# A change to a kernel

A Trainium2 kernel in raw Bass for eight cores. Each change is traced through the code before it is run; then its result is given, and at the end why.

## The inputs

From the reference program:

~~~python
kernel_name = 'mk_macaron_d1_jaxref_r4_af1aa5'
~~~

The reference program's inputs, by name, type and shape, before any split over the cores:

~~~text
L0_attn_x: float32 [16, 1024, 256]
L0_attn_norm_w: float32 [256]
L0_attn_w_in: float32 [256, 1024]
L0_attn_conv_w: float32 [512, 1, 4]
L0_attn_conv_b: float32 [512]
L0_attn_w_x: float32 [512, 48]
L0_attn_w_dt: float32 [16, 512]
L0_attn_b_dt: float32 [512]
L0_attn_A_log: float32 [512, 16]
L0_attn_D: float32 [512]
L0_attn_w_out: float32 [512, 256]
L0_ffn_w_gate: float32 [704, 256]
L0_ffn_w_up: float32 [704, 256]
L0_ffn_w_down: float32 [256, 704]
~~~

## The kernel

This version passes the check below. Parts that the changes do not touch are left out, as marked.

~~~python
import numpy as np
import concourse.bass as bass
from concourse import mybir
from contextlib import ExitStack
F32 = mybir.dt.float32
ALU = mybir.AluOpType
ACT = mybir.ActivationFunctionType
AX = mybir.AxisListType
P = 128
CORES = 8
SEQS, L, D = 2, 1024, 256
UT = 512
NU = SEQS * L // UT
PER_SEQ = L // UT
UK = UT // P
DI, NS, TAPS = 512, 16, 4
RANK = 16
FF = 704
BLK = 16
KD = D // P
ND = DI // P
FK = -(-FF // P)
BANK = 512
# ... lines 24 to 30 stand in the diff
TO_STEP = float(2 ** 22)
LEAST = 1.25 * TO_STEP
SIXTH_UP = float(np.float32((1.0 / 6.0) * (1.0 + 2.0 ** -22)))
UNSCALE = (1.0 / (6.0 * SIXTH_UP)) ** 2
TINY = 1e-12
ROW_B, ROW_C, ROW_DT = 0, NS, 2 * NS
ROWS = 3 * NS
FFN1, MIX, FFN2 = range(3)
# ... lines 39 to 45 stand in the diff
          ("PE", "ACT"): 197, ("PE", "DVE"): 197, ("PE", "PE"): 0, ("PE", "POOL"): 272, ("PE", "SP"): 200,
          ("POOL", "ACT"): 100, ("POOL", "DVE"): 167, ("POOL", "PE"): 200, ("POOL", "POOL"): 102, ("POOL", "SP"): 67,
          ("SP", "ACT"): 100, ("SP", "DVE"): 100, ("SP", "PE"): 100, ("SP", "POOL"): 100, ("SP", "SP"): 50}
CARRY_GROUPS = [range(0, NS // 2), range(NS // 2, NS)]
GROUPS = {(which, u): [range(UK)] for which in (FFN1, MIX, FFN2) for u in range(NU)}
GROUPS[MIX, 0] = [range(k, k + 1) for k in range(UK)]
GROUPS[FFN2, NU - 1] = [range(0, UK // 2), range(UK // 2, UK)]
BY_SCALAR = [(which, u) for which, u in GROUPS if u > 0 and which != FFN2 or u + 1 < NU and which == FFN2]
CHUNK = FF // 2
CHUNKS = FF // CHUNK
GU_PIECES = [(c, up) for c in range(CHUNKS) for up in range(2)]
GU_END = len(GU_PIECES) - 1
DOWN_PIECES = [(0, FK // 2), (FK // 2, FK)]
WEIGHTS = {"gate": [(0, BANK // P), (BANK // P, FK)], "up": [(0, BANK // P), (BANK // P, FK)], "down": [(0, D // P)]}
# ... lines 60 to 65 left out
def schedule():
    steps, last_of, on_port = {}, {}, set()
    def step(engine, ns, name, *args, after=(), follows=(), kind=None, lag=0):
        key = (engine, name, *args)
        if engine == "POOL" and name not in ("load", "add_up") or engine == "DVE" and (name in PORT_STEPS or PORT_PARTS.intersection(args)):
            on_port.add(key)
        kind = (engine, name, kind)
        before = {k: HOP_NS[k[0], engine] for k in after if not any(isinstance(n, int) and n < 0 for n in k)}
        if kind in last_of:
            before.setdefault(last_of[kind], 0)
        for k in follows:
# ... lines 77 to 83 stand in the diff
                          (("up", 1), 1100, 7000), (("down", 0), 550, 10000), ((1,), 550, 12000), ((2,), 550, 13500),
                          ((3,), 550, 15000), (("small",), 17500, 5500)):
        step("SP", ns, "load", *part, lag=lag)
    step("POOL", 1500, "load")
    for n, (w, tiles) in enumerate(WEIGHTS.items()):
        last_of_before = [("DVE", "weight", v, len(WEIGHTS[v]) - 1, "subtract") for v in list(WEIGHTS)[:n][-1:]]
        share = lambda ns, p: 70 + ns * (tiles[p][1] - tiles[p][0]) * (FF if w == "down" else D) // (FK * D)
        before = {p: [("SP", "load", w, p)] for p in range(len(tiles))}
        for part, ns in (("largest", 1600), ("scale", 50), ("inverse", 600), ("divide", 1600)):
# ... lines 93 to 119 left out
    for i, (which, u, k) in enumerate(TILES):
# ... lines 121 to 138 left out
        step("PE", 221, "x_turn", i, after=[("POOL", "x_step", i, "rescale"), ("PE", "gate_up", i - 1, GU_END),
                                            ("DVE", "ffn_out", i - 3)] + [("ACT", "weight", "gate", 1, "place")] * (i == 0))
        step("ACT", 312, "x_turn", i, after=[("PE", "x_turn", i)])
        def h_step(engine, ns, part, *after, chunk=None):
            step(engine, ns, "h_step", i, part, *(() if chunk is None else (chunk,)), kind=part, after=after)
        for piece, (c, up) in enumerate(GU_PIECES):
            last = ("up" if up else "silu", c - 1) if c else ("up" if up else "silu", CHUNKS - 1)
# ... lines 146 to 153 stand in the diff
        h_step("DVE", 350, "inverse", h("scale"))
        h_step("DVE", 800, "divide", h("inverse"), ("PE", "h_turn_rest", i - 2))
        h_step("ACT", 718, "size", h("divide"))
        h_step("DVE", 800, "add", ("ACT", "h_step", i, "size"))
        h_step("DVE", 800, "subtract", h("add"))
        h_step("POOL", 1386, "rescale", h("subtract"))
        step("PE", 434, "h_turn", i, after=[("POOL", "h_step", i, "rescale"), ("ACT", "x_turn", min(i + 2, NTILES - 1)),
# ... lines 161 to 164 left out
        for piece in range(len(DOWN_PIECES)):
# ... lines 166 to 170 left out
    def use(name, *args, parts, readers, bank=MIX_BANK, also=()):
        free_no, free = last_on.get(bank, (0, ("ACT", "weight", "down", 0, "place")))
        uses[(name, *args)] = (len(uses), free_no, bank)
        tensors = [("PE", name, *args, p) for p in range(len(parts))]
        for p, (ns, after) in enumerate(parts):
            step("PE", ns, name, *args, p, after=[*after, free], follows=tensors[:p][-1:] or last_use[:1] * (last_use[0] is not None))
        before = tensors[-1]
        for engine, ns in readers:
            same = engine == readers[-1][0] == last_use[1][0]
            step(engine, ns, name, *args, after=[before, *also], follows=last_use[1:] * same)
            before = (engine, name, *args)
        last_on[bank] = len(uses), before
        last_use[:] = tensors[-1], before
    def mixer_start(u):
# ... lines 185 to 212 left out
        use("turn_c", u, parts=[(150, [("ACT", "project_x", u), ("ACT", "term", NS * (u - 1) - 1, UK - 1)])],
            readers=[("ACT", 160)], bank=next_bank())
        for d in range(ND):
            use("project_dt", u, d, parts=[(856, [("ACT", "project_x", u), ("ACT", "term", NS * (u - 1) - 1, UK - 1)])],
                readers=[("ACT", 1190)], bank=next_bank())
# ... lines 218 to 238 left out
        if u == 0:
            banks[:] = [MIX_BANK, *TURNED]
        for d in range(ND):
            use("skip", u, d, parts=[(940, [])], readers=[("ACT", 527)], bank=next_bank(), also=[("POOL", "add_up", NS * u - NTERM)])
        step("SP", 100, "skip_out", u, after=[("ACT", "skip", u, ND - 1)], lag=4000)
    sp = lambda u, k: ("DVE" if u == 0 or k == 0 else "POOL", "softplus", u, k)
    product = lambda u, half=1: ("DVE", "delta_u", u, half) if u == 0 else ("POOL", "delta_u", u)
# ... lines 246 to 252 stand in the diff
                readers=[("DVE", 600)], bank=bank)
        if u + 1 < NU:
            for d in range(ND):
                gate(d)
                gated(d)
        else:
            for d in range(ND):
                gate(d)
            banks = [*TURNED, *DECAY_BANKS, MIX_BANK]
            for d in range(ND):
                gated(d, banks[d % len(banks)])
        for k2 in range(UK // 2):
# ... lines 265 to 271 stand in the diff
            if n >= NB:
                fetch(m)
            for half in range(2):
                step("POOL", 2350, "feed", m, half, after=[("SP", "b_fetch", m), product(u, half), ("PE", "turn_h", m - NST, UK - 1)] +
                     [("ACT", "carry", m - NST)] * ((m - NST) // NS % PER_SEQ + 1 < PER_SEQ))
                if u % PER_SEQ:
                    step("POOL", 200, "carry_in", m, half, after=[("POOL", "feed", m, half),
                                                                 ("POOL", "first_state", u, [n in g for g in CARRY_GROUPS].index(True))])
            for half in range(2):
# ... lines 281 to 283 left out
                         after=[sp(u, half if u == 0 else 1), ("DVE", "scan", c // ND, c % ND * 2 // ND), ("DVE", "clear_first")])
                step("DVE", 2210, "scan", m, half, after=[("ACT", "decay", m, d), ("POOL", "carry_in" if u % PER_SEQ else "feed", m, half)])
            if u % PER_SEQ + 1 < PER_SEQ:
                step("ACT", 100, "carry", m, after=[("DVE", "scan", m, 1)])
            for k in range(UK):
                t = UK * m + k - len(TURNED)
                step("PE", 470, "turn_h", m, k, after=[("DVE", "scan", m, 1), ("ACT", "term", t // UK, t % UK)] + [("ACT", "skip", 0, ND - 1)] * (t < 0))
# ... lines 291 to 297 stand in the diff
        if u + 1 < NU:
            mixer_start(u + 1)
        mixer_end(u)
    nexts, needs = {k: [] for k in steps}, {k: [] for k in steps}
    for key, (_, _, before) in steps.items():
        for k, hop in before.items():
# ... lines 304 to 314 stand in the diff
        ready = lambda c: max(c[0], port_free) if c[2] in on_port else c[0]
        while len(starts) < len(steps):
            now, _, e = min((max(free[e], min(map(ready, w))), max(free[e], min(w)[0]), e) for e, w in waiting.items() if w)
            chosen = min((c for c in waiting[e] if ready(c) <= now + PATIENCE_NS), key=lambda c: c[1:])
# ... lines 319 to 325 stand in the diff
            for k, delay in nexts[key]:
                at[k] = max(at[k], free[e] + delay)
# ... lines 328 to 342 stand in the diff
    for name, *args in order:
        if name in parts:
            parts[name](*args)
def macaron_kernel(nc, x, norm_w, w_in, conv_w, conv_b, w_x, w_dt, b_dt, a_log, d_skip, w_out,
                   w_gate, w_up, w_down, out):
    with ExitStack() as ctx:
        sb = lambda name, shape, dt=F32: ctx.enter_context(nc.sbuf_tensor(name, shape, dt))
        tokens = sb("tokens", [P, NU * UK, D])
        xnT = sb("xnT", [P, 2, KD, UT])
        delta = sb("delta", [P, 2, ND, UT])
        du = sb("du", [P, 2, ND, UT])
        terms = sb("terms", [P, NTERM, UK, DI])
        csb = sb("csb", [P, 2, UK, 2 * NS])
        xl_xn_f = sb("xl_xn_f", [P, ND, UT])
        conv_in = sb("conv_in", [P, ND, TAPS - 1 + UT])
# ... lines 358 to 364 stand in the diff
        b_sb = sb("b_sb", [P, NB, UT])
        carry_sb = sb("carry_sb", [P, ND, NS])
        first_decay = sb("first_decay", [P, ND, NS])
        b_rows = nc.dram_tensor("b_rows", (NU, NS, UT), F32, kind="Internal").ap()
# ... lines 369 to 375 stand in the diff
        hqT = sb("hqT", [P, FK, P])
        XB, HB = D // BLK, FF // BLK
        x_scale, x_inv, x_abs = sb("x_scale", [P, 2, XB]), sb("x_inv", [P, XB]), sb("x_abs", [P, XB])
        h_scale, h_abs = sb("h_scale", [P, 2, HB]), sb("h_abs", [P, HB])
        wgu = sb("wgu", [P, KD, 2 * FF])
        wd = sb("wd", [P, FK, D])
        win = sb("win", [P, KD, 2 * DI])
# ... lines 383 to 402 left out
        gate_bank, up_bank, b3 = bank(0), bank(1), bank(3)
        decay = bank(DECAY_BANKS[0], NDEC).rearrange("p (b t) -> p b t", t=BANK)
        names = """x_in_0 x_in_1 x_in_2 x_in_3 stored loaded gate_in_0 gate_in_1 up_in_0 up_in_1 down_in_0 rows_cleared ident_done
# ... lines 406 to 409 left out
            term_done skipped added_0 added_1 y_in tanh_z_done
            x_normed xq_step x_scaled x_size x_rounded xq_done xqT_ps xqT_sb gate_done gu_done tanh_g_done silu_done h_done h_step
            h_scaled h_size h_rounded hq_done hqT_ps hqT_sb down_ps ffn_done""".split()
        S = {n: ctx.enter_context(nc.semaphore(n)) for n in names}
        V, A, G, T = nc.vector, nc.scalar, nc.gpsimd, nc.tensor
        flat = lambda ap: ap.rearrange("p a b -> p (a b)")
        unit = lambda u: tokens[:, u * UK:(u + 1) * UK, :]
# ... lines 417 to 423 stand in the diff
        rest = FF - n_full * P
        FG, FD = FK * D, D // P * FF
        raws = {"gate": flat(delta[:, 0])[:, 0:FG], "up": flat(du[:, 0])[:, 0:FG], "down": terms.rearrange("p n k d -> p (n k d)")[:, 0:FD]}
        w_tile = lambda name, i: raws[name][:, i * D:(i + 1) * D]
        mag_w = flat(state[:, 0])[:, 0:FG]
        WB = FG // BLK
        abs_w, scale_w, inv_w = ({name: flat(state[:, 1])[:, (3 * n + k) * WB:(3 * n + k + 1) * WB] for k, name in enumerate(raws)}
                                 for n in range(3))
        GU_W = {"gate": (0, 0, 0.5 * UNSCALE), "up": (4, FF, UNSCALE)}
        DOWN_AT = 4
        def grid_ops(src, dst, mag, absmax, scale, inv, n):
            return dict(
# ... lines 436 to 439 left out
                add=lambda: V.scalar_tensor_tensor(dst, mag, LEAST, dst, ALU.max, ALU.add),
                subtract=lambda: V.scalar_tensor_tensor(dst, mag, LEAST, dst, ALU.max, ALU.subtract),
            )
        order, uses = schedule()
# ... lines 444 to 454 left out
        def norm_no(which, u, k):
            before = [w for w in GROUPS if norm_of(w[0]) == norm_of(which) and w < (which, u)]
            return sum(len(GROUPS[w]) for w in before) + [k in group for group in GROUPS[which, u]].index(True)
        def stats_no(which, u, group):
            before = [w for w in GROUPS if norm_of(w[0]) == norm_of(which) and w not in BY_SCALAR and w < (which, u)]
# ... lines 460 to 466 left out
        freed = lambda *use: (S["bank_free"], uses[use][0] + 1)
        mix_bank = lambda *use: bank(uses[use][2])
        SP_RESTS = 3
        delta_no = lambda u, half=1: half + 1 if u == 0 else u + 2
# ... lines 471 to 486 left out
        with nc.Block() as block:
            @block.sync
            def _(sp):
                def load(what, piece=None):
                    def feed_forward(name, w):
                        first, end = WEIGHTS[name][piece]
                        full = min(end, n_full)
                        sp.dma_start(raws[name][:, first * D:full * D].rearrange("p (i k) -> p i k", k=D),
                                     w[first * P:full * P, :].rearrange("(i p) k -> p i k", p=P))\
                            .then_inc(S[f"{name}_in_{piece}"], 16)
                        if end > n_full:
                            sp.dma_start(w_tile(name, n_full)[0:rest, :], w[n_full * P:FF, :])\
                                .then_inc(S[f"{name}_in_{piece}"], 16)
                    def tokens_in(u):
                        b, at = u // PER_SEQ, u % PER_SEQ * UT
# ... lines 502 to 524 left out
                def b_out(u):
                    sp.wait_ge(*freed("project_x", u))
                    sp.dma_start(b_rows[u], xd[ROW_B:ROW_B + NS, :]).then_inc(S["b_out"], 16)
                def b_fetch(m):
                    if m % NS == 0:
                        sp.wait_ge(S["b_out"], 16 * (m // NS + 1))
                    if m >= NB:
                        sp.wait_ge(S["drive_done"], 2 * (m - NB + 1))
                    sp.dma_start(b_sb[:, m % NB, :], b_rows[m // NS, m % NS].partition_broadcast(P))\
                        .then_inc(b_in(m)[0], 16)
                def ffn_out(i):
                    which, u, k = TILES[i]
                    if which == FFN2:
                        sp.wait_ge(S["ffn_done"], i + 1)
                        b, at = u // PER_SEQ, u % PER_SEQ * UT + k * P
                        sp.dma_start(out[b, at:at + P, :], unit(u)[:, k, :]).then_inc(S["stored"], 16)
                def skip_out(u):
                    sp.wait_ge(*freed("skip", u, ND - 1))
                    sp.dma_start(y_rows[u, 0], flat(terms[:, TERMS * u % NTERM])).then_inc(S["skipped"], 16)
                def y_in(u):
                    sp.wait_ge(S["delta_done"], delta_no(min(u + 1, NU - 1)))
# ... lines 546 to 549 left out
                sp.wait_ge(S["stored"], 16 * NU * UK)
            @block.gpsimd
            def _(g):
# ... lines 553 to 562 left out
                def weight(name, p, part):
                    if part == "rescale":
                        g.wait_ge(S["weights_q"], piece_steps[name, p, "subtract"])
# ... lines 566 to 568 left out
                def stats(which, u, group):
                    k = GROUPS[which, u][group]
                    no, of, k = norm_no(which, u, k[0]), norm_of(which), slice(k[0], k[-1] + 1)
                    mean, variance = mv[:, which, u, k, 0], mv[:, which, u, k, 1]
                    if (which, u) in BY_SCALAR:
                        g.wait_ge(S["stat_sums"], sums_no[which, u, group, 1])
                        G.tensor_scalar(variance, variance, 1.0 / D, LN_EPS, ALU.mult, ALU.add)\
                            .then_inc(S["rstd_done_" + of], 1)
                    else:
                        g.wait_ge(S["stats_done_" + of], stats_no(which, u, group) + 1)
                        G.tensor_scalar(mean, mean, -1.0, None, ALU.mult)
                        G.tensor_scalar(variance, variance, LN_EPS, None, ALU.add)\
                            .then_inc(S["rstd_done_" + of], 1)
                    g.wait_ge(S["rstd_done_" + of], 3 * no + 1)
                    G.tensor_tensor(rstd[:, which, u, k], variance, m_half[:, k], ALU.pow)\
                        .then_inc(S["rstd_done_" + of], 1)
                    g.wait_ge(S["rstd_done_" + of], 3 * no + 2)
                    G.tensor_tensor(mean, mean, rstd[:, which, u, k], ALU.mult)\
                        .then_inc(S["rstd_done_" + of], 1)
# ... lines 588 to 595 left out
                def keep_resid(u):
                    g.wait_ge(S["xl_done"], UK * (u + 1))
                    G.tensor_tensor(unit(u), unit(u), xl, ALU.add).then_inc(S["resid_done"], 1)
                def softplus(u, k):
                    if k == 1 and u:
                        g.wait_ge(S["sp_step"], 2 * u)
                        G.tensor_tensor(ln_sb[:, :, :], e_sb, ln_sb[:, :, :], ALU.subtract).then_inc(S["sp_rest"], 1)
# ... lines 603 to 605 left out
                def delta_u(u, half=None):
                    if u == 0:
                        return
                    g.wait_ge(S["delta_done"], delta_no(u))
                    g.wait_ge(S["u_done"], ND * (u + 1))
                    G.tensor_tensor(du[:, u % 2], delta[:, u % 2], u_act[:, :, :], ALU.mult).then_inc(S["du_done"], 1)
                def feed(m, half):
                    u, of = m // NS, slice(half * ND // 2, (half + 1) * ND // 2)
                    g.wait_ge(S["du_done"], delta_no(u, half))
                    if half == 0:
                        g.wait_ge(*b_in(m))
                        if m >= NST:
                            g.wait_ge(S["hT_ps"], UK * (m - NST + 1))
                            if seq_goes_on((m - NST) // NS):
                                g.wait_ge(S["carry_done"], carry_no(m - NST))
# ... lines 621 to 626 left out
                def add_up(m):
# ... lines 628 to 632 left out
                    if n == 0:
                        g.dma_start(to, flat(terms[:, term_of(m) % NTERM])).then_inc(done, 16)
                    else:
                        if n == 1:
                            g.wait_ge(S["skipped"], 16 * (u + 1))
                        g.dma_start(to, flat(terms[:, term_of(m) % NTERM]), accum_op=ALU.add).then_inc(done, 16)
                def first_state_of(u, group):
                    ns = slice(CARRY_GROUPS[group][0], CARRY_GROUPS[group][-1] + 1)
                    g.wait_ge(S["first_exp"], u // PER_SEQ + 1)
                    g.wait_ge(S["carry_done"], carry_no(NS * (u - 1) + ns.stop - 1))
                    G.tensor_tensor(first_decay[:, :, ns], first_decay[:, :, ns], carry_sb[:, :, ns], ALU.mult)\
                        .then_inc(S["first_done"], 1)
                def carry_in(m, half):
                    u, n = divmod(m, NS)
                    of = slice(half * ND // 2, (half + 1) * ND // 2)
# ... lines 648 to 650 left out
                    G.tensor_tensor(at_first, at_first, first_decay[:, of, n:n + 1], ALU.add).then_inc(S["drive_done"], 1)
# ... lines 652 to 657 left out
                def h_step(i, part):
                    hq = hq2[:, i % 2, :]
                    if part == "rescale":
                        g.wait_ge(S["h_rounded"], i + 1)
                        G.tensor_tensor(blocks(hq), blocks(hq), spread(h_scale[:, i % 2, :], P, HB), ALU.mult)\
                            .then_inc(S["hq_done"], 1)
# ... lines 664 to 667 left out
            def _(a):
                def weight(name, p, part):
# ... lines 670 to 675 left out
                    elif part == "place":
# ... lines 677 to 685 left out
                        else:
                            at, to, factor = GU_W[name]
# ... lines 688 to 691 left out
                def constants():
                    a.wait_ge(S["loaded"], 16 * n_loads[0])
                    A.activation(a_neg[:, :, :], a_neg[:, :, :], ACT.Exp).then_inc(S["small_a"], 1)
# ... lines 695 to 697 left out
                def stats(which, u, group, part):
# ... lines 699 to 703 left out
                    else:
                        a.wait_ge(*freed("project_out", u, tiles[-1] // 2))
# ... lines 706 to 714 left out
                def layer_norm(u, k):
                    a.wait_ge(S["rstd_done_mix"], 3 * norm_no(MIX, u, k) + 3)
                    if k == 0:
                        if u:
                            a.wait_ge(S["resid_done"], u)
                            if u == 1:
                                a.wait_ge(S["sp_rest"], SP_RESTS)
                            else:
                                a.wait_ge(*freed("project_out", u - 2, UK // 2 - 1))
# ... lines 724 to 733 left out
                def turn_in(u, c):
                    a.wait_ge(*filled("turn_in", u, c))
                    A.activation(xnT[:, u % 2, c, :], mix_bank("turn_in", u, c), ACT.Copy, scale=nw[:, c:c + 1])\
                        .then_inc(S["bank_free"], 1)
                def project_in(u, d):
                    if d == 0:
                        if u:
                            a.wait_ge(S["delta_done"], delta_no(u - 1))
# ... lines 742 to 744 left out
                    A.activation(conv[:, d, :], mix_bank("project_in", u, d), ACT.Identity, bias=cb[:, d:d + 1],
                                 scale=cw[:, d, TAPS - 1:TAPS]).then_inc(S["bank_free"], 1)
                def tanh_u(u, d):
# ... lines 748 to 750 left out
                    A.activation(tanh_u_sb[:, d % 2, :], conv[:, d, :], ACT.Tanh).then_inc(S["tanh_u_done"], 1)
                def project_x(u):
                    a.wait_ge(*filled("project_x", u))
                    if u:
                        a.wait_ge(S["b_out"], 16 * u)
                    if seq_goes_on(u):
                        A.activation(halo[:, u % PER_SEQ + 1], conv_in[:, :, UT:], ACT.Copy)
                    A.activation(xd[0:ROWS, :], mix_bank("project_x", u)[0:ROWS, :], ACT.Copy).then_inc(S["bank_free"], 1)
                def turn_c(u):
                    a.wait_ge(*filled("turn_c", u))
                    A.activation(csb[:, u % 2].rearrange("p t n -> p (t n)"), mix_bank("turn_c", u)[:, 0:UK * 2 * NS], ACT.Copy)\
                        .then_inc(S["bank_free"], 1)
                def project_dt(u, d):
                    a.wait_ge(*filled("project_dt", u, d))
                    A.activation(e_sb[:, d, :], mix_bank("project_dt", u, d), ACT.Abs, bias=bdt[:, d:d + 1])
                    A.activation(delta[:, u % 2, d, :], mix_bank("project_dt", u, d), ACT.Relu, bias=bdt[:, d:d + 1])\
                        .then_inc(S["bank_free"], 1)
                def log(u, part=None):
                    if part in (None, "exp"):
                        a.wait_ge(*freed("project_dt", u, ND - 1))
                        A.activation(e_sb, e_sb, ACT.Exp, scale=-1.0).then_inc(S["e_done"], 1)
                    if part != "exp":
                        of = slice(0, ND) if part is None else slice(part * ND // 2, (part + 1) * ND // 2)
                        a.wait_ge(S["e_done"], u + 1)
                        A.activation(ln_sb[:, of, :], e_sb[:, of, :], ACT.Ln, bias=1.0).then_inc(S["ln_done"], 1)
                def skip(u, d):
                    a.wait_ge(*filled("skip", u, d))
                    if d == 0 and u:
                        a.wait_ge(*landed(TERMS * u - NTERM))
                    A.activation(terms[:, TERMS * u % NTERM, :, d * P:(d + 1) * P],
                                 mix_bank("skip", u, d).rearrange("p (k d) -> p k d", d=P), ACT.Copy).then_inc(S["bank_free"], 1)
                def decay_of(m, d):
                    u, n, c = m // NS, m % NS, ND * m + d
                    if n == 0:
                        a.wait_ge(S["delta_done"], delta_no(u, d * 2 // ND))
                    if c == 0:
                        a.wait_ge(S["cleared"], 1)
                    if c >= NDEC:
                        a.wait_ge(S["scan_done"], (c - NDEC) * 2 // ND + 1)
                    A.activation(decay[:, c % NDEC, 1:], delta[:, u % 2, d, 1:], ACT.Exp, scale=a_neg[:, d, n:n + 1])\
                        .then_inc(S["decay_done"], 1)
                def first_decay_of(u):
                    a.wait_ge(S["first_arg"], u // PER_SEQ + 1)
                    A.activation(first_decay[:, :, :], first_decay[:, :, :], ACT.Exp).then_inc(S["first_exp"], 1)
# ... lines 795 to 799 left out
                def term(m, k):
                    u, n = divmod(m, NS)
                    a.wait_ge(S["hT_ps"], UK * m + k + 1)
                    if k == 0:
                        if n == 0:
                            a.wait_ge(*freed("turn_c", u))
                        if term_of(m) >= NTERM:
                            a.wait_ge(*landed(term_of(m) - NTERM))
                    A.activation(terms[:, term_of(m) % NTERM, k, :], bank(TURNED[k % len(TURNED)]), ACT.Copy,
# ... lines 809 to 820 stand in the diff
                        .then_inc(S["xqT_sb"], 1)
                def x_step(i, part):
                    if part == "norm":
                        which, u, tt = TILES[i]
                        a.wait_ge(S["rstd_done_ffn"], 3 * norm_no(which, u, tt) + 3)
                        if i >= 2:
                            a.wait_ge(S["xqT_ps"], i - 1)
                        normalise(xq2[:, i % 2, :], which, u, tt).then_inc(S["x_normed"], 1)
                    elif part == "size":
                        a.wait_ge(S["x_scaled"], i + 1)
                        A.activation(xm2[:, i % 2, :], xq2[:, i % 2, :], ACT.Abs, scale=TO_STEP)\
                            .then_inc(S["x_size"], 1)
                def h_step(i, part):
                    if part == "size":
                        a.wait_ge(S["h_scaled"], i + 1)
                        A.activation(hm2[:, i % 2, :], hq2[:, i % 2, :], ACT.Abs, scale=TO_STEP)\
# ... lines 837 to 845 stand in the diff
                        .then_inc(S["hqT_sb"], 1)
                def h_turn_rest(i):
                    a.wait_ge(S["hqT_ps"], 2 * i + 2)
                    A.activation(hqT[:, 4, :], b3[:, 0:P], ACT.Copy)
                    A.activation(hqT[0:rest, 5, :], b3[0:rest, P:2 * P], ACT.Copy).then_inc(S["hqT_sb"], 1)
                take(order["ACT"], dict(weight=weight, constants=constants, stats=stats, layer_norm=layer_norm,
                                 square=square, rms_norm=rms_norm, turn_in=turn_in, project_in=project_in, tanh_u=tanh_u, project_x=project_x, turn_c=turn_c,
# ... lines 853 to 857 left out
            def _(t):
# ... lines 859 to 879 left out
                def bank_is_free(*use):
                    if uses[use][1]:
                        t.wait_ge(S["bank_free"], uses[use][1])
                def turn_in(u, c, _):
# ... lines 884 to 891 left out
                def project_in(u, d, _):
                    t.wait_ge(*freed("turn_in", u, KD - 1))
# ... lines 894 to 906 left out
                def turn_c(u, _):
                    t.wait_ge(*freed("project_x", u))
# ... lines 909 to 917 left out
                def skip(u, d, _):
# ... lines 919 to 923 left out
                def turn_h(m, k):
                    before = UK * m + k - len(TURNED)
                    if before >= 0:
                        t.wait_ge(S["term_done"], before + 1)
                    else:
                        t.wait_ge(*freed("skip", 0, ND - 1))
# ... lines 930 to 935 left out
                def project_z(u, d, _):
# ... lines 937 to 941 left out
                def turn_y(u, d, _):
# ... lines 943 to 950 left out
                def project_out(u, k2, part):
                    if part == 0:
                        t.wait_ge(*freed("turn_y", u, ND - 1))
# ... lines 954 to 970 left out
                def gate_up(i, k):
# ... lines 972 to 974 left out
                    chunk, up = GU_PIECES[k]
                    if CHUNKS * i + chunk:
                        t.wait_ge(S["h_done" if up else "silu_done"], CHUNKS * i + chunk)
                    at = up * FF + chunk * CHUNK
# ... lines 979 to 991 left out
                def h_turn_rest(i):
# ... lines 993 to 995 left out
                    T.transpose(b3[0:rest, P:2 * P], hq[:, 5 * P:FF], ident[:, :]).then_inc(S["hqT_ps"], 1)
# ... lines 997 to 1006 left out
                take(order["PE"], dict(weight=weight, turn_in=turn_in, project_in=project_in, project_x=project_x,
                                 turn_c=turn_c, project_dt=project_dt, skip=skip, turn_h=turn_h,
                                 project_z=project_z, turn_y=turn_y, project_out=project_out, x_turn=x_turn,
                                 gate_up=gate_up, h_turn=h_turn, h_turn_rest=h_turn_rest, down=down))
            @block.vector
            def _(v):
# ... lines 1013 to 1042 left out
                def stats(which, u, group):
                    tiles = GROUPS[which, u][group]
                    no, of = stats_no(which, u, group), norm_of(which)
# ... lines 1046 to 1049 left out
                    else:
                        v.wait_ge(*freed("project_out", u, tiles[-1] // 2))
                    if no:
                        v.wait_ge(S["stats_done_" + of], no)
# ... lines 1054 to 1060 left out
                    last.then_inc(S["stats_done_" + of], 1)
                def tap(u, d, j):
                    if j == 1:
                        v.wait_ge(*freed("project_in", u, d))
# ... lines 1065 to 1072 left out
                def act_u(u, d):
                    v.wait_ge(S["tanh_u_done"], ND * u + d + 1)
                    if d == 0 and u:
                        v.wait_ge(S["du_done"], delta_no(u - 1))
                        v.wait_ge(*freed("skip", u - 1, ND - 1))
                    V.scalar_tensor_tensor(u_act[:, d, :], tanh_u_sb[:, d % 2, :], 1.0, conv[:, d, :],
                                           ALU.add, ALU.mult).then_inc(S["u_done"], 1)
                def softplus(u, part):
# ... lines 1081 to 1087 left out
                    elif part == "kept":
                        v.wait_ge(S["resid_done"], 1)
                        v.wait_ge(S["e_done"], 1)
                        V.tensor_scalar(lost, e_sb, 1.0, -1.0, ALU.add, ALU.add).then_inc(S["sp_rest"], 1)
                    elif part == "lost":
                        v.wait_ge(S["sp_rest"], 1)
                        V.tensor_tensor(lost, e_sb, lost, ALU.subtract).then_inc(S["sp_rest"], 1)
                    elif part == "rest":
                        v.wait_ge(S["sp_rest"], 2)
                        V.tensor_tensor(delta[:, 0], delta[:, 0], lost, ALU.add).then_inc(S["sp_rest"], 1)
                    elif u == 0:
                        of = slice(part * ND // 2, (part + 1) * ND // 2)
                        v.wait_ge(S["ln_done"], part + 1)
                        v.wait_ge(S["sp_rest"], SP_RESTS)
                        V.tensor_tensor(delta[:, 0, of], delta[:, 0, of], ln_sb[:, of, :], ALU.add).then_inc(S["delta_done"], 1)
                def delta_u(u, half=None):
                    if u == 0:
                        of = slice(half * ND // 2, (half + 1) * ND // 2)
                        v.wait_ge(S["delta_done"], half + 1)
                        v.wait_ge(S["u_done"], ND)
                        V.tensor_tensor(du[:, 0, of], delta[:, 0, of], u_act[:, of, :], ALU.mult).then_inc(S["du_done"], 1)
                def scan(m, half):
                    of = slice(half * ND // 2, (half + 1) * ND // 2)
                    at = (ND * m + half * ND // 2) % NDEC
                    v.wait_ge(S["decay_done"], ND * m + of.stop)
# ... lines 1113 to 1115 left out
                        .then_inc(S["scan_done"], 1)
                def clear_first():
                    v.wait_ge(*freed("project_dt", 0, ND - 1))
                    V.memset(decay[:, :, 0:1], 0.0).then_inc(S["cleared"], 1)
                def first_decay_of(u):
                    v.wait_ge(S["delta_done"], delta_no(u))
                    V.tensor_tensor(first_decay[:, :, :], a_neg[:, :, :],
# ... lines 1123 to 1136 stand in the diff
                    pair = flat(unit(u)[:, 2 * k2:2 * k2 + 2, :])
                    V.tensor_tensor(pair, pair, mix_bank("project_out", u, k2), ALU.add).then_inc(S["bank_free"], 1)
                def x_step(i, part):
                    xq, xm = xq2[:, i % 2, :], xm2[:, i % 2, :]
                    ops = grid_ops(xq, xq, xm, x_abs[:, :], x_scale[:, i % 2, :], x_inv[:, :], XB)
                    if part not in ops:
                        return
# ... lines 1144 to 1158 left out
                    elif part == "subtract":
                        ins.then_inc(S["x_rounded"], 1)
                    else:
                        chain("xq_step", ins)
                def h_step(i, part, chunk=None):
                    hq, hm = hq2[:, i % 2, :], hm2[:, i % 2, :]
                    ops = grid_ops(hm, hq, hm, h_abs[:, :], h_scale[:, i % 2, :], h_abs[:, :], HB)
# ... lines 1166 to 1174 stand in the diff
                        v.wait_ge(S["gu_done"], CHUNKS * i + chunk + 1)
                        V.tensor_tensor(hm[:, of], hm[:, of], up_bank[:, 0:CHUNK], ALU.mult).then_inc(S["h_done"], 1)
                    elif part in ops:
                        if part == "largest":
                            v.wait_ge(S["h_done"], CHUNKS * (i + 1))
                            if i:
                                v.wait_ge(S["h_step"], counts["h_step"])
                                v.wait_ge(S["h_scaled"], i)
                        elif part == "add":
                            v.wait_ge(S["h_size"], i + 1)
                        else:
                            v.wait_ge(S["h_step"], counts["h_step"])
                        if part == "scale" and i >= 2:
                            v.wait_ge(S["hq_done"], i - 1)
                        if part == "divide" and i >= 2:
                            v.wait_ge(S["hqT_ps"], 2 * i - 2)
                        ins = ops[part]()
                        if part == "divide":
                            ins.then_inc(S["h_scaled"], 1)
                        elif part == "subtract":
                            ins.then_inc(S["h_rounded"], 1)
                        else:
                            chain("h_step", ins)
                def ffn_out(i):
                    which, u, k = TILES[i]
                    v.wait_ge(S["down_ps"], i + 1)
                    V.scalar_tensor_tensor(unit(u)[:, k, :], b3[:, D:2 * D], 0.5, unit(u)[:, k, :],
                                           ALU.mult, ALU.add).then_inc(S["ffn_done"], 1)
                take(order["DVE"], dict(weight=weight, constants=constants, stats=stats, tap=tap, act_u=act_u,
                                 softplus=softplus, delta_u=delta_u, scan=scan, clear_first=clear_first,
                                 first_decay=first_decay_of,
                                 project_z=project_z, turn_y=turn_y, project_out=project_out, x_step=x_step,
                                 h_step=h_step, ffn_out=ffn_out))
# ... lines 1208 to 1210 left out
def kernel(**inputs):
# ... lines 1212 to 1215 left out
    for name in _INS:
# ... lines 1217 to 1219 left out
        args.append(nc.dram_tensor(f"in_{name}", shape, mybir.dt.from_np(a.dtype), kind="ExternalInput").ap())
    args.append(nc.dram_tensor("out_0", (SEQS, L, D), F32, kind="ExternalOutput").ap())
# ... lines 1222 to 1226 left out
~~~

## The check

Each version is built for the chip and then run in the instruction-level simulator with its race detector on. The run must end, and the outputs must be finite and agree with the reference within bounds. A version can fail by a data race, a semaphore race, a deadlock, NaN or inf, wrong values, a read of memory that it has not written, or a refusal by the build. The simulator fills memory that was never written with NaN and refuses most reads of bytes that still belong to an earlier tile.

## Change 1, to the kernel above

~~~diff
--- before.py
+++ after.py
@@ -24,7 +24,7 @@
 LN_EPS = 1e-5
 RMS_EPS = 2.0 ** -23
 MIX_BANK, TURNED, DECAY_BANKS = 5, (2, 4), (6, 7)
-NDEC, NST, NB, NTERM = len(DECAY_BANKS), 3, 3, 2
+NDEC, NST, NB, NTERM = len(DECAY_BANKS), 3, 3, 3
 TERMS, SUMS = NS + 1, 2
 sum_of, sum_no = lambda m: (m + 1) % SUMS, lambda m: m // SUMS + 1
 term_of = lambda m: m // NS * TERMS + 1 + m % NS
@@ -39,7 +39,19 @@
 TILES = [(FFN1, u, k) for u in range(NU) for k in range(UK)] + [(FFN2, u, k) for u in range(NU) for k in range(UK)]
 NTILES = len(TILES)
 ENGINES = ("SP", "POOL", "ACT", "PE", "DVE")
-PE_PACE = 1.2
+CLOCK_WINDOW_NS, CLOCK_SHARE, PE_PACE_BACK = 3413, 0.41, 1.05
+class Clock:
+    def __init__(self):
+        self.full, self.work, self.window = False, 0.0, 0
+    def run(self, at, work):
+        while work > 0:
+            while at >= (self.window + 1) * CLOCK_WINDOW_NS:
+                self.full, self.work = self.work >= CLOCK_SHARE * CLOCK_WINDOW_NS, 0.0
+                self.window += 1
+            pace = 1 if self.full else 2
+            took = min(work * pace, (self.window + 1) * CLOCK_WINDOW_NS - at)
+            at, work, self.work = at + took, work - took / pace, self.work + took / pace
+        return at
 PATIENCE_NS, ROUNDS = 40, 18
 HOP_NS = {("ACT", "ACT"): 50, ("ACT", "DVE"): 142, ("ACT", "PE"): 270, ("ACT", "POOL"): 218, ("ACT", "SP"): 145,
           ("DVE", "ACT"): 128, ("DVE", "DVE"): 127, ("DVE", "PE"): 200, ("DVE", "POOL"): 155, ("DVE", "SP"): 120,
@@ -77,7 +89,7 @@
             before.setdefault(k, 0)
         assert all(k in steps or k[1] in LATER for k in before), (key, before)
         last_of[kind] = key
-        steps[key] = (ns * PE_PACE if engine == "PE" else ns, lag, before)
+        steps[key] = (ns, lag, before)
     LATER = {"ffn_out", "h_turn", "x_turn", "h_step", "x_step", "project_out", "accumulate", "softplus", "keep_resid",
              "turn_y", "feed", "term", "add_up", "skip_out", "y_in", "gate_up", "skip", "delta_u", "h_turn_rest", "down", "scan", "project_x"}
     for part, ns, lag in ((("gate", 0), 550, 4200), (("gate", 1), 1100, 3600), ((0,), 550, 5500), (("up", 0), 550, 7000),
@@ -146,8 +158,8 @@
             step("PE", 1185, "gate_up", i, piece, after=[("ACT", "x_turn", i), ("DVE", "h_step", i if c else i - 1, *last)] +
                  [("ACT", "weight", "up", 1, "place")] * (i == 0))
             if up:
-                step("ACT", 393, "tanh_g", i, c, after=[("PE", "gate_up", i, piece - 1), ("DVE", "h_step", i - 1, "silu", c)])
-                h_step("DVE", 435, "silu", ("ACT", "tanh_g", i, c), h("subtract", i - 2), chunk=c)
+                step("ACT", 393, "tanh_g", i, c, after=[("PE", "gate_up", i, piece - 1), h("subtract", i - 2)])
+                h_step("DVE", 435, "silu", ("ACT", "tanh_g", i, c), chunk=c)
                 h_step("DVE", 435, "up", ("DVE", "h_step", i, "silu", c), ("PE", "gate_up", i, piece), chunk=c)
         h_step("DVE", 800, "largest", ("DVE", "h_step", i, "up", CHUNKS - 1), h("divide", i - 1))
         h_step("DVE", 100, "scale", h("largest"), ("POOL", "h_step", i - 2, "rescale"))
@@ -246,7 +258,9 @@
     def mixer_end(u):
         step("SP", 100, "y_in", u, after=[("POOL", "add_up", NS * (u + 1) - 1)] + [sp(u + 1, 1)] * (u + 1 < NU), lag=9000)
         def gate(d):
-            use("project_z", u, d, parts=[(1712, [product(u)] * (u + 1 == NU))], readers=[("ACT", 500), ("DVE", 600)])
+            use("project_z", u, d, parts=[(1712, [])], readers=[("ACT", 500), ("DVE", 600)],
+                also=[("POOL", "keep_resid", min(u + 1, NU - 1)), ("ACT", "turn_in", min(u + 1, NU - 1), KD - 1)] +
+                     [("DVE", "project_out", u - 1, UK // 2 - 1)] * (u + 1 == NU))
         def gated(d, bank=MIX_BANK):
             use("turn_y", u, d, parts=[(880, [("SP", "y_in", u),
                                               ("POOL", "keep_resid", min(u + 1, NU - 1))])],
@@ -265,7 +279,7 @@
             use("project_out", u, k2, parts=[(1700, [("DVE", "turn_y", u, ND - 1)])] * 2, readers=[("DVE", 600)],
                 bank=MIX_BANK if u + 1 < NU else (DECAY_BANKS[0], MIX_BANK)[k2 % 2])
     def fetch(m):
-        step("SP", 100, "b_fetch", m, after=[("POOL", "feed", m - NB, 1)] + [("SP", "b_out", m // NS)], lag=5000)
+        step("SP", 100, "b_fetch", m, after=[("POOL", "feed", m - NB, 1)] + [("SP", "b_out", m // NS)], lag=6500)
     def mixer_scan(u):
         for m in range(NS * u, NS * (u + 1)):
             n = m % NS
@@ -291,7 +305,7 @@
                 step("ACT", 613, "term", m, k, after=[("PE", "turn_h", m, k), ("ACT", "skip", u, ND - 1)] +
                      ([("POOL", "add_up", m - NTERM)] if n >= NTERM else [("SP", "skip_out", u)] * n))
             step("POOL", 900, "add_up", m, after=[("ACT", "term", m, UK - 1), ("POOL", "add_up", m - SUMS)] +
-                 [("SP", "skip_out", u)] * (n == 1), lag=9500)
+                 [("SP", "skip_out", u)] * (n == 1), lag=11500)
     mixer_start(0)
     for u in range(NU):
         mixer_scan(u)
@@ -304,11 +318,11 @@
             delay = hop and hop + steps[k][1]
             nexts[k].append((key, delay))
             needs[key].append((k, delay))
-    def plan(nexts, needs, rank):
+    def plan(nexts, needs, rank, clock=None):
         missing = {k: len(needs[k]) for k in steps}
         at, free = dict.fromkeys(steps, 0), dict.fromkeys(ENGINES, 0)
         waiting, starts, order = {e: [] for e in ENGINES}, {}, {e: [] for e in ENGINES}
-        port_free = 0
+        port_free, took = 0, {}
         for k in steps:
             if not missing[k]:
                 waiting[k[0]].append((0, -rank[k], k))
@@ -319,7 +333,9 @@
             waiting[e].remove(chosen)
             key = chosen[2]
             starts[key] = max(now, ready(chosen))
-            free[e] = starts[key] + steps[key][0]
+            ns = steps[key][0]
+            took[key] = (clock.run(starts[key], ns) - starts[key] if clock else ns * PE_PACE_BACK) if e == "PE" else ns
+            free[e] = starts[key] + took[key]
             if key in on_port:
                 port_free = free[e]
             order[e].append(key[1:])
@@ -328,15 +344,11 @@
                 missing[k] -= 1
                 if not missing[k]:
                     waiting[k[0]].append((at[k], -rank[k], k))
-        return starts, order, max(free.values())
-    def ends(starts):
-        return {k: starts[k] + steps[k][0] for k in steps}
+        return {k: starts[k] + took[k] for k in steps}, order, max(free.values())
     plans, rank = [], dict.fromkeys(steps, 0)
     for _ in range(ROUNDS):
-        starts, _, _ = plan(needs, nexts, rank)
-        rank = ends(starts)
-        starts, order, end = plan(nexts, needs, rank)
-        rank = ends(starts)
+        rank, _, _ = plan(needs, nexts, rank)
+        rank, order, end = plan(nexts, needs, rank, Clock())
         plans.append((end, len(plans), order))
     return min(plans)[2], uses
 def take(order, parts):
@@ -358,7 +370,6 @@
         conv = sb("conv", [P, ND, UT])
         u_act = sb("u_act", [P, ND, UT])
         tanh_u_sb = sb("tanh_u_sb", [P, 2, UT])
-        z_sb = sb("z_sb", [P, 2, UT])
         xd = sb("xd", [P, UT])
         halo = sb("halo", [P, 2, ND, TAPS - 1])
         state = sb("state", [P, NST, ND, UT])
@@ -369,7 +380,6 @@
         y_rows = nc.dram_tensor("y_rows", (NU, SUMS, P, UK * DI), F32, kind="Internal").ap()
         xq2 = sb("xq2", [P, 2, D])
         xm2 = sb("xm2", [P, 2, D])
-        th = sb("th", [P, FF])
         hq2 = sb("hq2", [P, 2, FF])
         hm2 = sb("hm2", [P, 2, FF])
         xqT = sb("xqT", [P, KD, P])
@@ -417,7 +427,6 @@
         xl = flat(xl_xn_f[:, 0:2, :]).rearrange("p (k d) -> p k d", d=D)
         xn = flat(xl_xn_f[:, 2:4, :]).rearrange("p (k d) -> p k d", d=D)
         fused = xl_xn_f
-        z_of = lambda u, d: z_sb[:, d % 2, :] if u + 1 < NU else u_act[:, d, :]
         e_sb, ln_sb = conv_in[:, :, 0:UT], conv
         y_back = [conv_in[:, :, 0:UT], conv[:, :, :]]
         n_full = FF // P
@@ -809,12 +818,11 @@
                                  scale=csb[:, u % 2, k, NS + n:NS + n + 1]).then_inc(S["term_done"], 1)
                 def project_z(u, d):
                     a.wait_ge(*filled("project_z", u, d))
-                    if u + 1 == NU:
-                        a.wait_ge(S["du_done"], delta_no(u))
-                        a.wait_ge(*freed("skip", u, ND - 1))
-                    elif d >= 2:
-                        a.wait_ge(*freed("turn_y", u, d - 2))
-                    A.activation(z_of(u, d), mix_bank("project_z", u, d), ACT.Tanh).then_inc(S["tanh_z_done"], 1)
+                    if d == 0:
+                        a.wait_ge(S["resid_done"], min(u + 2, NU))
+                        if u + 1 == NU:
+                            a.wait_ge(*freed("project_out", u - 1, UK // 2 - 1))
+                    A.activation(fused[:, d, :], mix_bank("project_z", u, d), ACT.Tanh).then_inc(S["tanh_z_done"], 1)
                 def x_turn(i):
                     a.wait_ge(S["xqT_ps"], i + 1)
                     A.activation(xqT[:, :, :].rearrange("p c t -> p (c t)"), b3[:, 0:KD * P], ACT.Copy)\
@@ -837,9 +845,9 @@
                             .then_inc(S["h_size"], 1)
                 def tanh_g(i, c):
                     a.wait_ge(S["gate_done"], CHUNKS * i + c + 1)
-                    if i:
-                        a.wait_ge(S["silu_done"], CHUNKS * (i - 1) + c + 1)
-                    A.activation(th[:, c * CHUNK:(c + 1) * CHUNK], gate_bank[:, 0:CHUNK], ACT.Tanh).then_inc(S["tanh_g_done"], 1)
+                    if i >= 2:
+                        a.wait_ge(S["h_rounded"], i - 1)
+                    A.activation(hm2[:, i % 2, c * CHUNK:(c + 1) * CHUNK], gate_bank[:, 0:CHUNK], ACT.Tanh).then_inc(S["tanh_g_done"], 1)
                 def h_turn(i):
                     a.wait_ge(S["hqT_ps"], 2 * i + 1)
                     A.activation(hqT[:, 0:4, :].rearrange("p c t -> p (c t)"), b3, ACT.Copy)\
@@ -1123,14 +1131,12 @@
                                     delta[:, u % 2, :, 0:1].to_broadcast([P, ND, NS]), ALU.mult).then_inc(S["first_arg"], 1)
                 def project_z(u, d):
                     v.wait_ge(S["tanh_z_done"], ND * u + d + 1)
-                    V.scalar_tensor_tensor(z_of(u, d), z_of(u, d), 1.0, mix_bank("project_z", u, d), ALU.add, ALU.mult)\
+                    V.scalar_tensor_tensor(fused[:, d, :], fused[:, d, :], 1.0, mix_bank("project_z", u, d), ALU.add, ALU.mult)\
                         .then_inc(S["bank_free"], 1)
                 def turn_y(u, d):
-                    if d == 0:
-                        v.wait_ge(S["resid_done"], min(u + 2, NU))
                     v.wait_ge(*freed("project_z", u, d))
                     v.wait_ge(*filled("turn_y", u, d))
-                    V.tensor_tensor(fused[:, d, :], z_of(u, d), mix_bank("turn_y", u, d), ALU.mult).then_inc(S["bank_free"], 1)
+                    V.tensor_tensor(fused[:, d, :], fused[:, d, :], mix_bank("turn_y", u, d), ALU.mult).then_inc(S["bank_free"], 1)
                 def project_out(u, k2):
                     v.wait_ge(S["resid_done"], u + 1)
                     v.wait_ge(*filled("project_out", u, k2))
@@ -1166,9 +1172,7 @@
                     of = None if chunk is None else slice(chunk * CHUNK, (chunk + 1) * CHUNK)
                     if part == "silu":
                         v.wait_ge(S["tanh_g_done"], CHUNKS * i + chunk + 1)
-                        if i >= 2:
-                            v.wait_ge(S["h_rounded"], i - 1)
-                        V.scalar_tensor_tensor(hm[:, of], th[:, of], 1.0, gate_bank[:, 0:CHUNK], ALU.add, ALU.mult)\
+                        V.scalar_tensor_tensor(hm[:, of], hm[:, of], 1.0, gate_bank[:, 0:CHUNK], ALU.add, ALU.mult)\
                             .then_inc(S["silu_done"], 1)
                     elif part == "up":
                         v.wait_ge(S["silu_done"], CHUNKS * i + chunk + 1)
~~~

### Trace

1. The hunks in order.
- Constants: `NTERM` goes from 2 to 3. This touches `terms`, every `% NTERM`, and the `landed(... - NTERM)` waits.
- `PE_PACE` becomes `CLOCK_WINDOW_NS, CLOCK_SHARE, PE_PACE_BACK` and class `Clock`. These are planner only.
- `steps[key] = (ns, lag, before)`.
- `tanh_g` and `silu` plan edges: `h("subtract", i - 2)` moves to `tanh_g`, and the edge to `silu` of tile i-1 goes.
- `project_z` plan edges: `product(u)` goes. `also` adds `keep_resid`, `turn_in`, and, for the last unit, `project_out`.
- Lags of `b_fetch` and `add_up`.
- `plan` gets `clock` and `took`, and returns ends.
- `z_sb`, `th` and `z_of` go.
- ACT `project_z` writes `fused[:, d, :]` with new waits.
- ACT `tanh_g` writes `hm2` and waits on `h_rounded`.
- DVE `project_z` and `turn_y` work in place in `fused`. `silu` works in place in `hm` without its `h_rounded` wait.

2. Space. `terms` is 3·4·512·4 = 24576 bytes against 16384, so +8192. `z_sb` was 4096 and `th` 2816, together 6912. The growth is 1280 bytes. The printed tensors after the change:
- `tokens` 16384, `xnT` 8192, `delta` 16384, `du` 16384, `terms` 24576: 81920.
- `csb` 1024, `xl_xn_f` 8192, `conv_in` 8240, `conv` 8192, `u_act` 8192, `tanh_u_sb` 4096, `xd` 2048, `halo` 96: 122000.
- `state` 24576, `b_sb` 6144, two of 256: 153232.
- `xq2`, `xm2` 4096, `hq2`, `hm2` 11264, `xqT` 1024, `hqT` 3072, scales 784: 173472.
- `wgu` 11264, `wd` 6144, `win` 8192: 199072.

The Trainium skill's SBUF page gives about 208 KiB usable. That leaves about 13,800 for the small tensors in the omitted lines, so the total cannot be formed. A few weights (`w_out` alone is 4096, `w_dt` as rows 2048) leave a plausible margin. This stays a small open risk.

3. Does the planner still run? `took` is set for each key before the return reads it. The backward call passes no clock and uses `ns * PE_PACE_BACK`. In `Clock.run`, if the work fits the window, `took = work * pace` and the remainder becomes exactly 0. If not, `at` moves to the boundary and the inner `while` advances `window`. PE starts never go backwards, so one clock per plan suffices. `ends` has no printed caller left. It terminates.

4. `terms` slots with NTERM 3, TERMS 17. Unit 0: skip is number 0 in slot 0, m=0 is 1 in slot 1, m=1 is 2 in slot 2. For m=1, `term_of(m) >= NTERM` is 2 >= 3, no wait, and slot 2 is fresh. For m=2, number 3 is in slot 0 and waits `landed(0)`, the skip. m=3 is number 4, waits `landed(1)`, which is m=0. Unit 1: skip is number 17 in slot 2 and waits `landed(14)`, m=13, also slot 2. m=16 is 18 in slot 0 and waits 15 (m=14). m=17 is 19 in slot 1 and waits 16 (m=15). m=18 is 20 in slot 2 and waits 17, the skip. The last, m=63, is number 67 in slot 1 and waits 64 (m=60). Every number has the slot of the number it waits for. The body of `landed` is left out. With NTERM 2 it already received skip numbers (m=1 waited on 0) and term numbers, so both classes of argument are old ones.

5. Was the accumulate order a by-product of NTERM = SUMS? Before, `term(m)` waited for sum m-2, so `add_up(m)` was ordered after it for free. Now `term(m)` waits for m-3, and `add_up(m)` with `accum_op=ALU.add` on the same `y_rows` row needs its own wait for m-2. The Trainium skill's DMA page says that an accumulate beside another access of its bytes can be lost without a semaphore wait. The deciding lines, 628 to 632, are left out. The printed part has an explicit `g.wait_ge(S["skipped"], 16 * (u + 1))` at n == 1, which was redundant under NTERM 2, and the plan carries `("POOL", "add_up", m - SUMS)` as its own edge. Nothing printed shows a missing wait. The point stays open, with the signs on the safe side.

6. Can a wait without a plan edge make a cycle? At n = 0 and 1 of a later unit the plan gives `[("SP", "skip_out", u)] * n`, while ACT waits for m=14 and m=15 in unit 1. A cycle through the wait for m=15 needs a POOL step before `add_up(15)` that depends on ACT work after `term(17, 0)`, such as `feed(20)`, through `turn_h(17, 3)` and `term(17, 1)`. In the plan `add_up(15)` is ready about 11500 ns after `add_up(13)`, the same event that holds `skip` of unit 1. Four skip uses and a `skip_out` lag of 4000 then stand before `term(17, 0)`. POOL would have to pass over a ready step for several microseconds. The old code had a tighter unplanned wait, m=16 on m=15. A cycle is unlikely, though no printed edge excludes it.

7. `fused` is `xl_xn_f`: `xl` is d 0 and 1, `xn` is d 2 and 3. Does the tanh of unit u overwrite unit u+1's norm data? `mixer_start(u + 1)` is traced before `mixer_end(u)`. `xl` is read by `keep_resid(u+1)`, and ACT waits `resid_done` >= `min(u + 2, NU)`: 2 for u=0, 4 for u=3. `xn` is read by PE `turn_in(u+1, c)`. ACT's own `turn_in` waits on `filled("turn_in", u, c)`, and `also` places `("ACT", "turn_in", min(u + 1, NU - 1), KD - 1)` before ACT's `project_z`. The PE reads have thus been waited for on the same queue. ACT wrote `xn` before those PE reads. This closes.

8. Does the tanh of unit u overwrite `fused` while `project_out(u-1)` reads it? For u=1, `layer_norm(2)` on ACT waits `freed("project_out", 0, 1)` and precedes `turn_in(2)`. For u=2, `layer_norm(3)` waits for unit 1. For u=3, the new `a.wait_ge(*freed("project_out", u - 1, UK // 2 - 1))` covers unit 2. For u=0 the earlier user of the buffer appears to be `lost`, and `layer_norm(1)` waits `sp_rest` >= 3. Closed.

9. In-place chain: ACT writes `fused[:, d]`, DVE waits `tanh_z_done` and multiplies with the bank, `turn_y` waits `freed("project_z", u, d)` and `filled`, and `project_out` comes after `turn_y(u, ND - 1)`. In unit 3 all four gates finish first, each in its own d. The removed wait on `turn_y(u, d - 2)` guarded `z_sb`'s two slots, and `du_done` and skip guarded `u_act`, which is no longer written here. Each DVE operation has one PSUM input, which is legal. ACT and DVE read the bank one after the other.

10. Does dropping the skip wait unsettle `bank_free`? `project_z(3, 0)` uses `MIX_BANK`, whose previous use is `project_out(2, 1)`, so PE's `bank_is_free` wait puts it after every earlier skip of unit 3. The count stays ordered.

11. `hm2`: the last reader of slot i%2 from tile i-2 is DVE `subtract`, which reads `mag`. It increments `h_rounded` to i-1, and ACT waits for i-1. i=2 waits 1; i=31 waits 30. i=0 and 1 have fresh slots. `silu` waits `tanh_g_done` `CHUNKS * i + chunk + 1`, which now also carries the order after tile i-2. Chunk 1's tanh writes columns 352:704 while DVE works in 0:352. `gate_bank` for the next chunk waits `silu_done`, so the tanh and the earlier `silu` do not meet in one bank. The plan edge `h("subtract", i - 2)` on `tanh_g` matches the wait.

12. Weighing. No printed line shows a fault. The riskiest new access is the tanh write into `fused`. It is closed by the `resid_done` wait, the `turn_in` edge and the `project_out` waits. The open points are the hidden wait in `add_up`, the SBUF total, and the unplanned term waits, in that order, and each leans to safe. The forecast is a pass.

Verdict before the run: it passes the check (chance of passing: 83 in 100).

### Result

The version passed the check.

## Why change 1 passed

A near version deadlocked:

~~~text
DeadlockException: Deadlock detected!
simulate(): machine quiescent with 34 timeline(s) still parked — deadlock:
  core 0 I-1309: parked on SemWait { wait: SyncWait { sync_type: semaphore, id: 156, ant_name: Some("hT_ps"), wait_mode: sem_ge_imm, wait_value: Some(240), wait_reg: None }, receive_overhead_ns: 35 }
  core 0 I-247: parked on SemWait { wait: SyncWait { sync_type: semaphore, id: 184, ant_name: Some("ffn_done"), wait_mode: sem_ge_imm, wait_value: Some(23), wait_reg: None }, receive_overhead_ns: 0 }
[cut]
~~~

From that version to this one:

~~~diff
--- before.py
+++ after.py
@@ -40,5 +40,5 @@
 NTILES = len(TILES)
 ENGINES = ("SP", "POOL", "ACT", "PE", "DVE")
-CLOCK_WINDOW_NS, CLOCK_SHARE, PE_PACE_BACK = 3413, 0.41, 1.15
+CLOCK_WINDOW_NS, CLOCK_SHARE, PE_PACE_BACK = 3413, 0.41, 1.05
 class Clock:
     def __init__(self):
@@ -823,6 +823,4 @@
                         if u + 1 == NU:
                             a.wait_ge(*freed("project_out", u - 1, UK // 2 - 1))
-                    elif d >= 2:
-                        a.wait_ge(*freed("turn_y", u, d - 2))
                     A.activation(fused[:, d, :], mix_bank("project_z", u, d), ACT.Tanh).then_inc(S["tanh_z_done"], 1)
                 def x_turn(i):
~~~

The easiest place to break is ACT's `project_z`. In this version it waits at `d == 0` for `resid_done` and, in the last unit, for the earlier `project_out`. Each `d` has its own `fused[:, d, :]`, so no slot is reused within a unit and no wait on `turn_y` is needed.

The near version kept `elif d >= 2:` with `freed("turn_y", u, d - 2)`. In the last unit `mixer_end` traces all four `gate(d)` before any `gated(d)`, so `uses` numbers `turn_y(3, 0)` after `project_z(3, 3)`. At d=2 ACT therefore waits for a `bank_free` count that includes DVE's increment for `project_z(3, 2)`. DVE gives it only after `tanh_z_done`, which comes from that same ACT step. That cycle holds on every schedule. The rule comes from the code.

The kernel before the change had the same wait, but `if u + 1 == NU:` shut it out of the last unit. In units 0 to 2 `turn_y(u, d - 2)` is numbered before `project_z(u, d)`.

The printed part of the message does not name the ACT wait. Its `hT_ps` wait for 240 is the count of `turn_h(59, 3)`, likely `feed(62, 0)` on POOL behind the stopped ACT. `ffn_done` at 23 is the output of tile 22, also downstream. The pace 1.15 against 1.05 only moves the order; it was not run separately.

On a chip. No chip run of this version is shown, and a pass in the simulator leaves that open.

The trace in hindsight. The forecast was right. Steps 7 to 9 decided it: they order the tanh into `fused` after the reads of `xl`, `xn` and the earlier `project_out`, and step 9 says correctly that the removed `turn_y` wait guarded the two `z_sb` slots. It did not look at where `turn_y` is numbered in the last unit, which is what makes that wait fatal if kept. The space sum recounts to 199072 bytes, with about 13,800 left. Steps 2, 4 and 5 rested on left-out lines, step 6 on an estimate of the plan, and part of step 8 on a guess about `lost`. The pass settles the space total, which the build checks, and, for the simulator, the order of the accumulates and the unplanned `term` waits.

To carry over. When a kernel gives a buffer one slot per index in place of two, check that each slot-reuse wait goes with it. Where waits share one counter, compare the awaited use's number with the waiting step's own number in the last iteration, whose order may differ.
